# Expert FFN of both layers: gathered-row column layout, half widths on the narrow path, and the PSUM columns read beyond them

A Trainium2 kernel in raw Bass, reviewed for correctness before it was run.

## The reference

~~~python
import numpy as np
import jax
import jax.numpy as jnp
def _softmax(x, axis=-1):
    return jax.nn.softmax(x, axis=axis)
def _gelu(x):
    return jax.nn.gelu(x, approximate=True)
def _silu(x):
    return jax.nn.silu(x)
def _sigmoid(x):
    return jax.nn.sigmoid(x)
def _layernorm(x, axis=-1, eps=1e-05):
    m = jnp.mean(x, axis=axis, keepdims=True)
    v = jnp.var(x, axis=axis, keepdims=True)
    return (x - m) / jnp.sqrt(v + eps)
def _scatter_add(tgt, idx, src, axis=0):
    return tgt.at[idx].add(src)
def _segment_sum(src, seg, n):
    return jax.ops.segment_sum(src, seg, n)
kernel_name = 'mk_xattn_ffn_d2_seqx_r4_8e1316'
def setup_inputs(seed: int=0):
    np.random.seed(seed)
    _w = jnp.asarray
    def _rec_inputs():
        import jax
        import jax.numpy as jnp
        _rk = jax.random.key(seed)
        x = 7.22e-05 + 1 * jax.random.normal(jax.random.fold_in(_rk, 1), (16, 112, 256), jnp.float32)
        _lenS = 112 - jax.random.randint(jax.random.fold_in(_rk, 7), (16,), 0, max(1, 112 // 4) + 1, jnp.int32)
        _lenS2 = 375 - jax.random.randint(jax.random.fold_in(_rk, 8), (16,), 0, max(1, 375 // 4) + 1, jnp.int32)
        _ctx_1024P = jax.random.normal(jax.random.fold_in(_rk, 11), (16, 16, 256), jnp.float32)
        _ctx_1024c = jax.random.dirichlet(jax.random.fold_in(_rk, 511), 0.3 * jnp.ones((16,), jnp.float32), (16, 375))
        _ctx_1024t = jnp.einsum('bsk,bkd->bsd', _ctx_1024c, _ctx_1024P)
        _ctx_1024t = _ctx_1024t * jax.lax.rsqrt(jnp.mean(jnp.square(_ctx_1024t)) + 1e-12) * 0.953939
        ctx_1024 = 4.13588e-05 + 0.999923 * (_ctx_1024t + 0.3 * jax.random.normal(jax.random.fold_in(_rk, 611), (16, 375, 256), jnp.float32))
        _validS = jnp.arange(112)[None, :] < _lenS[:, None]
        _validS2 = jnp.arange(375)[None, :] < _lenS2[:, None]
        _causal = jnp.tril(jnp.ones((112, 112), dtype=bool))
        mask_1x1xSxS2_ff0 = jnp.where(jnp.ones((1, 1, 112, 375), dtype=bool), 0.0, -1000000000.0).astype(jnp.float32)
        mask_BxS_bk1 = jnp.broadcast_to(_validS[:, :], (16, 112))
        return (x, ctx_1024, mask_1x1xSxS2_ff0, mask_BxS_bk1)
    x, ctx_1024, mask_1x1xSxS2_ff0, mask_BxS_bk1 = _rec_inputs()
    def _L0_xattn_setup():
        import jax, jax.numpy as jnp
        import numpy as np
        import math
        B, S, D, H = (4, 512, 256, 16)
        HD = D // H
        key = jax.random.key(seed)
        ks = jax.random.split(key, 7)
        scale = 1.0 / math.sqrt(D)
        return {'q': jax.random.normal(ks[0], (B, S, D), jnp.float32), 'k': jax.random.normal(ks[1], (B, S, D), jnp.float32), 'v': jax.random.normal(ks[2], (B, S, D), jnp.float32), 'mask': jnp.zeros((1, 1, S, S), jnp.float32), 'wq': jax.random.normal(ks[3], (D, D), jnp.float32) * scale, 'wk': jax.random.normal(ks[4], (D, D), jnp.float32) * scale, 'wv': jax.random.normal(ks[5], (D, D), jnp.float32) * scale, 'wo': jax.random.normal(ks[6], (D, D), jnp.float32) * scale}
    _L0_xattn_all = _L0_xattn_setup()
    _L0_xattn_in = {k: v for k, v in _L0_xattn_all.items() if k in ('wq', 'wk', 'wv', 'wo')}
    del _L0_xattn_all
    def _L0_ffn_setup():
        import jax, jax.numpy as jnp
        import numpy as np
        TOP_K = 2
        CAP_FACTOR = 1.25
        def _gelu(x):
            return 0.5 * x * (1.0 + jnp.tanh(jnp.sqrt(2.0 / jnp.pi) * (x + 0.044715 * x ** 3)))
        key = jax.random.key(seed)
        ks = jax.random.split(key, 6)
        B, S, D, F, E = (4, 512, 256, 1024, 8)
        return {'hidden_states': jax.random.normal(ks[0], (B, S, D), dtype=jnp.float32), 'wr': jax.random.normal(ks[1], (E, D), dtype=jnp.float32) * 0.02, 'w1': jax.random.normal(ks[2], (E, D, F), dtype=jnp.float32) * 0.02, 'b1': jnp.zeros((E, F), dtype=jnp.float32), 'w2': jax.random.normal(ks[3], (E, F, D), dtype=jnp.float32) * 0.02, 'b2': jnp.zeros((E, D), dtype=jnp.float32)}
    _L0_ffn_all = _L0_ffn_setup()
    _L0_ffn_in = {k: v for k, v in _L0_ffn_all.items() if k in ('wr', 'w1', 'b1', 'w2', 'b2')}
    del _L0_ffn_all
    def _L1_xattn_setup():
        import jax, jax.numpy as jnp
        import numpy as np
        B, S, D = (16, 512, 256)
        NEG_BIG = 1000000000.0
        key0 = jax.random.key(seed)
        kq, kk, kv, km = jax.random.split(key0, 4)
        query = jax.random.normal(kq, (B, S, D), dtype=jnp.float32)
        key = jax.random.normal(kk, (B, S, D), dtype=jnp.float32)
        value = jax.random.normal(kv, (B, S, D), dtype=jnp.float32)
        mask = jax.random.randint(km, (B, S), 0, 2).astype(jnp.bool_)
        return {'query': query, 'key': key, 'value': value, 'mask': mask}
    _L1_xattn_all = _L1_xattn_setup()
    _L1_xattn_in = {k: v for k, v in _L1_xattn_all.items() if k in ()}
    del _L1_xattn_all
    def _L1_ffn_setup():
        import jax, jax.numpy as jnp
        import numpy as np
        E = 8
        JITTER = 0.01
        def _sparse_mixer_routing(logits):
            top_vals, top_idx = jax.lax.top_k(logits, 2)
            eidx = jnp.arange(logits.shape[-1])
            def _multiplier(thr, base_logits, idx):
                factor = jnp.maximum(jnp.abs(logits), thr)
                mask = (thr - logits) / factor > 2.0 * JITTER
                probs = jax.nn.softmax(jnp.where(mask, -jnp.inf, base_logits), axis=-1)
                return jnp.take_along_axis(probs, idx, axis=-1)
            mult1 = _multiplier(top_vals[:, :1], logits, top_idx[:, :1])
            scat = jnp.where(eidx[None, :] == top_idx[:, :1], -jnp.inf, logits)
            mult2 = _multiplier(top_vals[:, 1:2], scat, top_idx[:, 1:2])
            return (jnp.concatenate([mult1, mult2], axis=-1), top_idx)
        key = jax.random.key(seed)
        ks = jax.random.split(key, 5)
        H, F = (256, 1024)
        scale = 0.02
        return {'hidden_states': jax.random.normal(ks[0], (1, 512, H), jnp.float32), 'gate_w': jax.random.normal(ks[1], (H, E), jnp.float32) * scale, 'w1': jax.random.normal(ks[2], (E, H, F), jnp.float32) * scale, 'w2': jax.random.normal(ks[3], (E, F, H), jnp.float32) * scale, 'w3': jax.random.normal(ks[4], (E, H, F), jnp.float32) * scale}
    _L1_ffn_all = _L1_ffn_setup()
    _L1_ffn_in = {k: v for k, v in _L1_ffn_all.items() if k in ('gate_w', 'w1', 'w2', 'w3')}
    del _L1_ffn_all
    return {'x': x, 'ctx_1024': ctx_1024, 'mask_1x1xSxS2_ff0': mask_1x1xSxS2_ff0, 'mask_BxS_bk1': mask_BxS_bk1, 'L0_xattn_wq': _L0_xattn_in['wq'], 'L0_xattn_wk': _L0_xattn_in['wk'], 'L0_xattn_wv': _L0_xattn_in['wv'], 'L0_xattn_wo': _L0_xattn_in['wo'], 'L0_ffn_wr': _L0_ffn_in['wr'], 'L0_ffn_w1': _L0_ffn_in['w1'], 'L0_ffn_b1': _L0_ffn_in['b1'], 'L0_ffn_w2': _L0_ffn_in['w2'], 'L0_ffn_b2': _L0_ffn_in['b2'], 'L1_ffn_gate_w': _L1_ffn_in['gate_w'], 'L1_ffn_w1': _L1_ffn_in['w1'], 'L1_ffn_w2': _L1_ffn_in['w2'], 'L1_ffn_w3': _L1_ffn_in['w3']}
def reference(x, ctx_1024, mask_1x1xSxS2_ff0, mask_BxS_bk1, L0_xattn_wq, L0_xattn_wk, L0_xattn_wv, L0_xattn_wo, L0_ffn_wr, L0_ffn_w1, L0_ffn_b1, L0_ffn_w2, L0_ffn_b2, L1_ffn_gate_w, L1_ffn_w1, L1_ffn_w2, L1_ffn_w3):
    import jax
    import jax.numpy as jnp
    def _L0_xattn_ref(q, k, v, mask, wq, wk, wv, wo):
        import jax, jax.numpy as jnp
        import numpy as np
        import math
        B, S, D, H = (4, 512, 256, 16)
        HD = D // H
        bsz, seqlen, _ = q.shape
        xq = (q @ wq).reshape(bsz, seqlen, H, HD).transpose(0, 2, 1, 3)
        xk = (k @ wk).reshape(bsz, k.shape[1], H, HD).transpose(0, 2, 1, 3)
        xv = (v @ wv).reshape(bsz, v.shape[1], H, HD).transpose(0, 2, 1, 3)
        scores = jnp.einsum('bhqd,bhkd->bhqk', xq, xk) / math.sqrt(HD)
        scores = scores + mask
        attn = jax.nn.softmax(scores.astype(jnp.float32), axis=-1)
        out = jnp.einsum('bhqk,bhkd->bhqd', attn, xv)
        out = out.transpose(0, 2, 1, 3).reshape(bsz, seqlen, -1)
        return out @ wo
    def _L0_ffn_ref(hidden_states, wr, w1, b1, w2, b2):
        import jax, jax.numpy as jnp
        import numpy as np
        TOP_K = 2
        CAP_FACTOR = 1.25
        def _gelu(x):
            return 0.5 * x * (1.0 + jnp.tanh(jnp.sqrt(2.0 / jnp.pi) * (x + 0.044715 * x ** 3)))
        B, S, D = hidden_states.shape
        E = wr.shape[0]
        x = hidden_states.reshape(-1, D)
        T = x.shape[0]
        logits = x @ wr.T
        vals, idx = jax.lax.top_k(logits, TOP_K)
        sparse = jnp.full((T, E), -jnp.inf, dtype=logits.dtype)
        sparse = sparse.at[jnp.arange(T)[:, None], idx].set(vals)
        gating = jax.nn.softmax(sparse, axis=-1)
        cap = max(8, int(max(1, T * TOP_K // E) * CAP_FACTOR))
        mask = (idx[:, :, None] == jnp.arange(E)).any(axis=1)
        pos = jnp.cumsum(mask.astype(jnp.int32), axis=0) - 1
        keep = mask & (pos < cap)
        slot = jnp.where(keep, pos, cap)
        e_grid = jnp.broadcast_to(jnp.arange(E)[None, :], (T, E))
        t_grid = jnp.broadcast_to(jnp.arange(T)[:, None], (T, E))
        dispatch = jnp.full((E, cap + 1), T, dtype=jnp.int32)
        dispatch = dispatch.at[e_grid, slot].set(t_grid)[:, :cap]
        x_pad = jnp.concatenate([x, jnp.zeros((1, D), x.dtype)], axis=0)
        g_pad = jnp.concatenate([gating, jnp.zeros((1, E), gating.dtype)], axis=0)
        xg = x_pad[dispatch]
        h = _gelu(jnp.einsum('ecd,edf->ecf', xg, w1) + b1[:, None, :])
        y = jnp.einsum('ecf,efd->ecd', h, w2) + b2[:, None, :]
        g = g_pad[dispatch, jnp.arange(E)[:, None]]
        wy = y * g[..., None]
        out = jax.ops.segment_sum(wy.reshape(-1, D), dispatch.reshape(-1), num_segments=T + 1)[:T]
        return out.reshape(B, S, D)
    def _L1_xattn_ref(query, key, value, mask):
        import jax, jax.numpy as jnp
        import numpy as np
        B, S, D = (16, 512, 256)
        NEG_BIG = 1000000000.0
        d = query.shape[-1]
        scale = 1.0 / jnp.sqrt(jnp.asarray(d, dtype=query.dtype))
        e = jnp.einsum('bid,bjd->bij', query, key) * scale
        m = mask.astype(query.dtype)[:, :, None]
        e = e - (1.0 - m) * NEG_BIG
        a = jax.nn.softmax(e, axis=-1)
        return jnp.einsum('bij,bjd->bid', a, value)
    def _L1_ffn_ref(hidden_states, gate_w, w1, w2, w3):
        import jax, jax.numpy as jnp
        import numpy as np
        E = 8
        JITTER = 0.01
        def _sparse_mixer_routing(logits):
            top_vals, top_idx = jax.lax.top_k(logits, 2)
            eidx = jnp.arange(logits.shape[-1])
            def _multiplier(thr, base_logits, idx):
                factor = jnp.maximum(jnp.abs(logits), thr)
                mask = (thr - logits) / factor > 2.0 * JITTER
                probs = jax.nn.softmax(jnp.where(mask, -jnp.inf, base_logits), axis=-1)
                return jnp.take_along_axis(probs, idx, axis=-1)
            mult1 = _multiplier(top_vals[:, :1], logits, top_idx[:, :1])
            scat = jnp.where(eidx[None, :] == top_idx[:, :1], -jnp.inf, logits)
            mult2 = _multiplier(top_vals[:, 1:2], scat, top_idx[:, 1:2])
            return (jnp.concatenate([mult1, mult2], axis=-1), top_idx)
        B, S, H = hidden_states.shape
        x = hidden_states.reshape(-1, H)
        logits = x @ gate_w
        mult, sel = _sparse_mixer_routing(logits)
        w = jnp.sum(mult[:, :, None] * (sel[:, :, None] == jnp.arange(E)[None, None, :]), axis=1)
        h = jax.nn.silu(jnp.einsum('th,ehf->etf', x, w1)) * jnp.einsum('th,ehf->etf', x, w3)
        out = jnp.einsum('etf,efh,te->th', h, w2, w)
        return out.reshape(B, S, H)
    x = x + _L0_xattn_ref(_layernorm(x, axis=-1), ctx_1024, ctx_1024, mask_1x1xSxS2_ff0, L0_xattn_wq, L0_xattn_wk, L0_xattn_wv, L0_xattn_wo)
    x = x + _L0_ffn_ref(_layernorm(x, axis=-1), L0_ffn_wr, L0_ffn_w1, L0_ffn_b1, L0_ffn_w2, L0_ffn_b2)
    x = x + _L1_xattn_ref(_layernorm(x, axis=-1), ctx_1024, ctx_1024, mask_BxS_bk1)
    x = x + _L1_ffn_ref(_layernorm(x, axis=-1), L1_ffn_gate_w, L1_ffn_w1, L1_ffn_w2, L1_ffn_w3)
    return x
_drawn_inputs = setup_inputs
def setup_inputs(seed=0):
    import zlib
    import numpy as np
    out = dict(_drawn_inputs(seed))
    spreads = {'L0_ffn_b1': (0.0, 0.361), 'L0_ffn_b2': (0.0, 0.1)}
    factors = {}
    for name, (base, spread) in spreads.items():
        noise = np.random.default_rng([zlib.crc32(name.encode()), seed]).standard_normal(out[name].shape)
        drawn = base * np.exp(spread * noise) if base else spread * noise
        out[name] = jnp.asarray(drawn.astype(out[name].dtype))
    for name, factor in factors.items():
        out[name] = (out[name] * factor).astype(out[name].dtype)
    return out
~~~

## The kernel before

This version passed the check below.

Parts that the change does not touch are left out, as marked.

~~~python
from contextlib import ExitStack
import concourse.bass as bass
from concourse import mybir
F32 = mybir.dt.float32
F32R = mybir.dt.float32r
I32 = mybir.dt.int32
U8 = mybir.dt.uint8
ALU = mybir.AluOpType
ACT = mybir.ActivationFunctionType
AX = mybir.AxisListType
B, S, D, KEYS = 16, 112, 256, 375
H, HD = 16, 16
E, F = 8, 1024
T = B * S
N = B * H
CAP = 560
NARROW = 448
HALF = 280
ROWS = E * CAP
DUMP = ROWS
CAPX = T
ROWS2 = E * CAPX
RW, RW_ID = 268, 264
KC = 125
KP = 376
NEG_BIG = 1.0e9
EPS = 1e-5
C_ID, C_TRI, C_ONE, C_RANK, C_CAP, C_CAP2, C_I, C_J, C_P, C_N = \
    0, 128, 240, 368, 376, 384, 392, 402, 422, 424
NI, NJ = 10, 20
NR, NR0, NSTG = 10, 1, 4
NCHUNK = 80
XLOADS = ((0, 2), (2, 4), (4, 8), (8, B))
KTERMS, QTERMS = (0, 1, 0), (0, 0, 1)
K_LANDED, Q_LANDED = 16 * 3, 16 * 2 * 3
ROWS_KQ = 96
NPT = 8
NY = 4
# ... lines 39 to 49 left out
def build_kernel(nc, x, ctx_n, ctx_t, mask, bmask, wq, wk, wv, wo, wrt, w1, b1, w2, b2, gw, v1, v2, v3, const, out):
    top = ExitStack()
    with top:
        def sb(name, shape, dt=F32, at=top):
            return at.enter_context(nc.sbuf_tensor(name, shape, dt))
        def sem(name):
            return top.enter_context(nc.semaphore(name))
        def sems(name, n):
            return [sem(f"{name}{i}") for i in range(n)]
        ps = top.enter_context(nc.psum_tensor("ps", [128, 8, 512], F32))
        k_d = nc.dram_tensor("k_scratch", [2, 2 * HD, 2, H // 2, KP], F32)
        q_d = nc.dram_tensor("q_scratch", [2, 2 * HD, 2, H // 2, 2 * S], F32)
        xg_d = nc.dram_tensor("xg_scratch", [ROWS, RW], F32)
        x_d = nc.dram_tensor("x_scratch", [T, D], F32)
        xg2_d = nc.dram_tensor("xg2_scratch", [ROWS2 + 128, RW], F32)
        cst = sb("cst", [128, C_N])
        XF = sb("X", [128, B, D])
        XNF = sb("XN", [128, B, RW])
        X, XN = XF[0:S], XNF[0:S]
# ... lines 69 to 73 left out
        XT = sb("XT", [128, 3, 2, S])
# ... lines 75 to 79 left out
        R = {n: sb("r_" + n, [S, B, E]) for n in ("m", "l2", "pg")}
# ... lines 81 to 85 left out
        toki = sb("toki", [S, B], I32)
        ident = cst[:, C_ID:C_ID + 128]
        ov = {n: sb("o_" + n, [128, *shape], dt) for n, shape, dt in (
            ("n", [E], F32), ("i", [E, NI], F32), ("nb", [E], F32), ("end", [E], F32), ("st", [E], F32),
            ("b", [E], F32), ("c", [E], F32), ("cur", [NJ, E], F32), ("t", [NJ, E], F32), ("row", [NJ], F32),
            ("lim", [NJ], F32), ("ex", [NJ], F32), ("rowi", [NJ], I32), ("exi", [NJ], I32), ("flag", [NJ], I32))}
        WG = sb("WG", [128, NSTG, 1024])
        WH = [sb(f"WH{n}", [128, 1024], F32R) for n in range(NR0)]
        WL = [sb(f"WL{n}", [128, 1024], F32R) for n in range(NR0)]
        B1 = sb("B1", [128, E, 8])
        A = ExitStack()
# ... lines 97 to 100 left out
        CT = sb("CT", [128, 2, 2, KP], at=A)
        CH = sb("CH", [128, 2, KP], F32R, at=A)
        CL = sb("CL", [128, 2, KP], F32R, at=A)
        XH = sb("XH", [128, 2, 2, S], F32R, at=A)
        XL = sb("XL", [128, 2, 2, S], F32R, at=A)
        QHL = sb("QHL", [128, 2, 2, 2 * S], F32R, at=A)
        KHL = sb("KHL", [128, 2, 2, KP], F32R, at=A)
        QH, QL, KH, KL = QHL[:, 0], QHL[:, 1], KHL[:, 0], KHL[:, 1]
        QST = sb("QST", [128, 2, 2, H // 2, 2 * S], F32R, at=A)
        KST = sb("KST", [128, 2, H // 2, KP], F32R, at=A)
        VV = sb("VV", [KC, 2, 3, H, 2 * HD], at=A)
        NS = sb("NS", [S, 4, KEYS], at=A)
        MN = sb("MN", [S, 4], at=A)
        PP = sb("PP", [S, 4, KEYS], at=A)
        PT = sb("PT", [KC, NPT, 3 * S], at=A)
        OT = sb("OT", [128, 2, 8, 32], at=A)
        OS = sb("OS", [128, 2, 8, 1], at=A)
        ON = sb("ON", [128, 8, 2, HD], at=A)
        OR = sb("OR", [128, 2, 128], at=A)
        A.close()
        G = ExitStack()
# ... lines 122 to 124 left out
        def expert_buffers(n):
            at = ExitStack()
            made = [sb(f"{name}{n}", shape, dt, at=at) for name, shape, dt in (
                ("XG", [S, 2, 5, RW], F32), ("XGH", [128, 2, CAP], F32R), ("XGL", [128, 2, CAP], F32R),
                ("HTH", [128, 8, CAP], F32R), ("HTL", [128, 8, CAP], F32R), ("GT", [128, 3, HALF], F32),
                ("YY", [S, NY, D], F32))]
            at.close()
# ... lines 132 to 143 left out
        CN = sb("CN", [KC, 4, 3, D], at=Cx)
        Cx.close()
        ebufs.append(expert_buffers(1))
        G.close()
        W2O, XO, YO = XF[:, 0:8, :], XNF[:, 0, :], XNF[:, 1, 0:D]
        XOT, GO = (XNF[:, n, 0:w].rearrange("p (k s) -> p k s", k=2) for n, w in ((2, 256), (3, 2 * E)))
        HO = XNF[:, 4:8, 0:256].rearrange("p a (b s) -> p a b s", b=2)
        WAF, WBF = (v.rearrange("p a b -> p (a b)")[:, 0:2048] for v in (XF[:, 8:16, :], XNF[:, 8:16, :]))
        WA, WB = (v.rearrange("p (k f) -> p k f", k=2) for v in (WAF, WBF))
        out2 = out.rearrange("b s d -> (b s) d")
        d_cst, d_x0, d_mask_x1, d_small_x2, d_wo = (sem("d_" + n) for n in ("cst", "x0", "mask_x1", "small_x2", "wo"))
        d_wqkv, d_ct = sems("d_wqkv", 3), sems("d_ct", 2)
        d_z, d_z2 = sem("d_z"), sem("d_z2")
# ... lines 157 to 163 left out
        d_qst, d_kst, d_qw, d_kw, stack_z = sems("d_qst", 2), sems("d_kst", 2), sem("d_qw"), sem("d_kw"), sem("stack_z")
        qk_done, min_done, exp_done, pt_done, cp_done, pv_done, pvo_done, orm_done, xadd_done = (sem(n) for n in (
            "qk_done", "min_done", "exp_done", "pt_done", "cp_done", "pv_done", "pvo_done", "orm_done", "xadd_done"))
        var1, rs1, xn1, eps = (sem(n) for n in ("var1", "rs1", "xn1", "eps"))
        var2, rs2, xn2, xt2, lg2 = (sem(n) for n in ("var2", "rs2", "xn2", "xt2", "lg2"))
# ... lines 169 to 171 left out
        d_xg, d_xg_first, d_b2 = sems("d_xg", 2), sems("d_xg_first", 2), sem("d_b2")
        xgh, xgl, h_mm, g_act, hh, hl_dve, hl_pool, y_mm, y_out = ([sem(f"{n}_{l}") for l in (0, 1)] for n in (
            "xgh", "xgl", "h_mm", "g_act", "hh", "hl_dve", "hl_pool", "y_mm", "y_out"))
        g_mul = sem("g_mul")
        d_add0, d_add, y_gated = sems("d_add0", NY), sems("d_add", NY), sem("y_gated")
        d_xd, d_xl, d_c2, d_cn, d_o = sem("d_xd"), sems("d_xl", len(XLOADS)), sems("d_c2", 4), sems("d_cn", 4), sem("d_o")
        var3, rs34, xn3, xt3, sc3, min3, exp3, rc3, pt3, cp3, pv3 = (sem(n) for n in (
            "var3", "rs34", "xn3", "xt3", "sc3", "min3", "exp3", "rc3", "pt3", "cp3", "pv3"))
        res3, var4, xn4, xt4, lg4 = (sem(n) for n in ("res3", "var4", "xn4", "xt4", "lg4"))
        o_n, o_flag = sem("o_n"), sem("o_flag")
        d_ow = sems("d_ow", 5)
        o_xt, o_mm, o_g, o_h, o_h2, o_y = (sem(n) for n in ("o_xt", "o_mm", "o_g", "o_h", "o_h2", "o_y"))
        class Chain:
            n, at, eps = 0, 0, 0
        banks = Banks()
        def wl_of(n):
            return (wl_pool, n // 4 + 1) if n % 4 == 3 else (wl_dve, n // 4 * 3 + n % 4 + 1)
        def ring_free(n):
            m = n - NR
            if m < 4 * E:
                return (h_mm[0], 16 * (m // 4 + 1)) if m % 4 < 2 else (y_mm[0], 5 * (m // 4 + 1))
            m -= 4 * E
            return (h_mm[1], 32 * (m // 6 + 1)) if m % 6 < 4 else (y_mm[1], 5 * (m // 6 + 1))
        def row_done(layer, n):
            return (d_add0, d_add)[layer][n % NY], 16 * (n // NY + 1)
        def stacked(slots, n):
            return slots[n % 2], (K_LANDED if slots is d_kst else Q_LANDED) * (n // 2 + 1)
        def hl_of(gi):
            return gi // 2 + 1, (gi + 1) // 2
        chunk_src = []
        for ex in range(E):
            chunk_src += [w1[ex, k * 128:(k + 1) * 128, :] for k in range(2)]
            chunk_src += [w2[ex, k * 512:(k + 1) * 512, :].rearrange("(k p) f -> p k f", p=128) for k in range(2)]
        for ex in range(E):
            for v in (v1, v3):
                chunk_src += [v[ex, k * 128:(k + 1) * 128, :] for k in range(2)]
            chunk_src += [v2[ex, k * 512:(k + 1) * 512, :].rearrange("(k p) f -> p k f", p=128) for k in range(2)]
        def side_chunk(layer, ex, hf, f):
            if layer == 0 and ex == 0:
                at = {(0, 1): 5, (0, 3): 6, (0, 5): 7, (1, 1): 8, (1, 3): 9}
                return at.get((hf, f))
            n = (4 * ex if layer == 0 else 4 * E + 6 * ex) + 8 + hf
            return n if f == 3 and n < NCHUNK else None
        def chunk(c):
            return WH[c % NR], WL[c % NR]
        def batch_order():
            return [divmod(n, H) for n in range(N + 3 * H)]
        def logits_step(b):
            return divmod(H * (b + 2) + 1 if b < B - 2 else H * (b + 1) + H - 1, H)
        def after_logits(step, n):
            return next((b for b in range(B) if H * logits_step(b)[0] + logits_step(b)[1] + n == H * step[0] + step[1]), None)
        def counts_due(step, n=0):
# ... lines 224 to 230 left out
        flat = lambda v: v.rearrange("p b e -> p (b e)")
        def three(out_ap, pairs, e):
            steps = [(l[i], r[j]) for l, r in pairs for i, j in ((0, 0), (0, 1), (1, 0))]
            for n, (l, r) in enumerate(steps):
                m = e.matmul(out_ap, l, r, start=n == 0, stop=n == len(steps) - 1)
# ... lines 236 to 243 left out
        def pe_x_transposes(e, src, bk):
            for k in range(2):
                t = e.transpose(ps[:, bk, k * S:(k + 1) * S], src[:, k * 128:(k + 1) * 128], ident[0:S, 0:S])
            return t
        def pe_router(e, w, j, bk):
# ... lines 249 to 251 left out
        def pe_counts(e, c, b0, nb, bk, before):
            last = nb == 1 and c == 0
            t = e.matmul(ps[0:S, bk, 0:nb * E], cst[0:S, C_TRI:C_TRI + S], flat(R["m"][:, b0:b0 + nb, :]), start=True, stop=last)
            ones = cst[0:S, C_ONE:C_ONE + S]
            for h in range(nb - 1):
                t = e.matmul(ps[0:S, bk, (h + 1) * E:nb * E], ones,
                             R["m"][:, b0 + h:b0 + h + 1, :].broadcast_to([S, nb - 1 - h, E]), start=False, stop=h == nb - 2 and c == 0)
            if c:
                e.wait_ge(r_ms, before + c)
                t = e.matmul(ps[0:S, bk, 0:nb * E], ones, msum[:, c - 1:c, :].broadcast_to([S, nb, E]), start=False, stop=True)
            return t
        def pe_attention0(e):
# ... lines 264 to 269 left out
            def project_q(p):
# ... lines 271 to 275 left out
                for g in range(2):
                    m = three(ps[:, bk, g * 2 * S:(g + 1) * 2 * S],
                              [((wqh[:, k, g * 128:(g + 1) * 128], wql[:, k, g * 128:(g + 1) * 128]), (xh[:, k, :], xl[:, k, :]))
                               for k in range(2)], e)
                m.then_inc(full(bk), 1)
            def project_k(b, g):
# ... lines 282 to 284 left out
                e.wait_ge(cl_done, b + 1)
                three(ps[:, bk, 0:KP], [((wkh[:, k, g * 128:(g + 1) * 128], wkl[:, k, g * 128:(g + 1) * 128]),
                                         (CH[:, k, :], CL[:, k, :])) for k in range(2)], e).then_inc(full(bk), 1)
            def project_v(b, c):
                bk = pe_bank(e, ("v", b, c), v_done, 3 * b + c + 1)
                if b == 0:
                    e.wait_ge(w_lo, 3)
                three(ps[0:KC, bk, 0:D], [((CH[:, k, c * KC:(c + 1) * KC], CL[:, k, c * KC:(c + 1) * KC]),
                                           (wvh[:, k, :], wvl[:, k, :])) for k in range(2)], e).then_inc(full(bk), 1)
            def project_out(b):
# ... lines 295 to 315 left out
            def head_scores(n):
# ... lines 317 to 321 left out
                if n >= 3:
                    e.wait_ge(min_done, n - 2)
                o = b % 2 * S
                e.matmul(ps[0:S, n % 3, 0:KP], QST[0:ROWS_KQ, b // 2 % 2, up, j, o:o + S], KST[0:ROWS_KQ, b % 2, j, :],
                         start=True, stop=True).then_inc(qk_done, 1)
            def head_transposes(n):
                e.wait_ge(exp_done, n + 1)
                if n >= 2:
                    e.wait_ge(cp_done, n - 1)
                for c in range(3):
                    t = e.transpose(ps[0:KC, 3 + n % 2, c * S:(c + 1) * S], PP[:, n % 4, c * KC:(c + 1) * KC], ident[0:S, 0:S])
                t.then_inc(pt_done, 1)
            def heads_values(n0):
                b, g = n0 // H, n0 % H // 4
                e.wait_ge(cp_done, n0 + 4)
                e.wait_ge(v_done, 3 * b + 3)
                if g == 0:
# ... lines 339 to 380 left out
                    route_logits(after_logits((b, h), 0))
                if counts_due((b, h)) is not None:
                    route_counts(counts_due((b, h)))
        def pe_flags(e, layer):
            bk = pe_bank(e, ("fl", layer), r_fl, layer + 1)
            c = (len(CHUNKS0), len(CHUNKS1))[layer]
            e.wait_ge(r_ms, len(CHUNKS0) * layer + c)
            e.matmul(ps[0:1, bk, 0:E], cst[0:S, C_ONE:C_ONE + 1], msum[:, c - 1, :], start=True, stop=True).then_inc(full(bk), 1)
        def pe_experts(e, layer, between=None):
            base, per, mats = (0, 4, 1) if layer == 0 else (4 * E, 6, 2)
            XG, XGH, XGL, HTH, HTL, GT, YY = ebufs[layer]
            def transposes(ex, c0):
                u, n = ex % 2, min(2, 5 - c0)
                bk = pe_bank(e, ("g", layer, ex, c0), xgl[layer], 3 * ex + c0 // 2 + 1)
                if ex or c0 == 0:
                    e.wait_ge(d_xg[u], 16 * (ex // 2 + 1) + 16 * 4 * layer)
                else:
                    e.wait_ge(d_xg_first[c0 // 2 - 1], 16 * (layer + 1))
                for c in range(c0, c0 + n):
                    for k in range(2):
                        o = (c - c0) * S + k * n * S
                        t = e.transpose(ps[:, bk, o:o + S], XG[:, u, c, k * 128:(k + 1) * 128], ident[0:S, 0:S])
                t.then_inc(full(bk), 1)
            def hidden(ex, hf, width):
                cols = slice(hf * HALF, hf * HALF + width)
                for f in range(8):
                    for w in range(mats):
                        un = ((ex * 2 + hf) * 8 + f) * mats + w
                        bk = un % 4
                        if un >= 4:
                            if layer == 0:
                                e.wait_ge(g_act[0], un - 3)
                            elif w == 0:
                                e.wait_ge(g_act[1], (un - 4) // 2 + 1)
                            else:
                                e.wait_ge(g_mul, (un - 4) // 2 + 1)
                        if layer == 1 and ex == E - 1 and hf == 0 and f < 2:
                            e.wait_ge(o_h, 8)
                        pairs = []
                        for k in range(2):
                            c = base + per * ex + 2 * w + k
                            hi, lo = chunk(c)
                            if hf == 0 and f == 0:
                                e.wait_ge(*wl_of(c))
                            pairs.append(((hi[:, f * 128:(f + 1) * 128], lo[:, f * 128:(f + 1) * 128]), (XGH[:, k, cols], XGL[:, k, cols])))
                        three(ps[:, bk, 0:width], pairs, e).then_inc(h_mm[layer], 1)
            def rows_out(ex, c, full):
                n = 5 * ex + c
                bk = 4 + n % 2
                if n >= 2:
                    e.wait_ge(y_out[layer], n - 1)
                if layer == 1 and ex == E - 1 and c == 0:
                    e.wait_ge(o_y, 1)
                if c == 0:
                    for k in range(2):
                        e.wait_ge(*wl_of(base + per * ex + per - 2 + k))
                if c in (0, 2):
                    by_dve, by_pool = hl_of((ex * 2 + c // 2) * 8 + 7)
                    e.wait_ge(hl_dve[layer], by_dve)
                    e.wait_ge(hl_pool[layer], by_pool)
                pairs = []
                for k in range(8):
                    hi, lo = chunk(base + per * ex + per - 2 + k // 4)
                    o = slice((k % 4) * D, (k % 4 + 1) * D)
                    pairs.append(((HTH[:, k, c * S:(c + 1) * S], HTL[:, k, c * S:(c + 1) * S]), (hi[:, o], lo[:, o])))
                if full:
                    three(ps[0:S, bk, 0:D], pairs, e).then_inc(y_mm[layer], 1)
                else:
                    e.matmul(ps[0:S, bk, 0:D], pairs[7][0][0], pairs[7][1][0], start=True, stop=True).then_inc(y_mm[layer], 1)
            for c0 in (0, 2, 4):
                transposes(0, c0)
            for ex in range(E):
                if ex == 0:
                    e.wait_ge(r_fl, layer + 1)
                e.wait_ge(xgl[layer], 3 * ex + 2)
                hidden(ex, 0, HALF)
                e.wait_ge(xgl[layer], 3 * (ex + 1))
                with e.If(e.value_load(fl[0:1, layer, ex:ex + 1], min_val=0, max_val=1)):
                    hidden(ex, 1, HALF)
                with e.Else():
                    hidden(ex, 1, NARROW - HALF)
                for c in range(4):
                    if ex + 1 < E and c in (0, 2):
                        transposes(ex + 1, c)
                    rows_out(ex, c, True)
                if ex + 1 < E:
                    transposes(ex + 1, 4)
                with e.If(e.value_load(fl[0:1, layer, ex:ex + 1], min_val=0, max_val=1)):
                    rows_out(ex, 4, True)
                with e.Else():
                    rows_out(ex, 4, False)
                if between and ex == E - 2:
                    between()
        def pe_attention1(e):
            def queries(b):
                bk = pe_bank(e, ("x3", b), xt3, b + 1)
                e.wait_ge(xn3, b + 1)
                pe_x_transposes(e, XN[:, b, :], bk).then_inc(full(bk), 1)
            def scores(b):
                e.wait_ge(xt3, b + 1)
                e.wait_ge(d_c2[b % 4], 16 * (b // 4 + 1))
                if b >= 2:
                    e.wait_ge(min3, b - 1)
                for k in range(2):
                    m = e.matmul(ps[0:S, b % 2, 0:KEYS], XT3[:, b % 2, k, :], CT2[:, b % 4, k, :], start=k == 0, stop=k == 1)
                m.then_inc(sc3, 1)
            def transposes(b):
# ... lines 488 to 490 left out
                for c in range(3):
                    t = e.transpose(ps[0:KC, 2 + b % 2, c * S:(c + 1) * S], PP2[:, b % 2, c * KC:(c + 1) * KC], ident[0:S, 0:S])
                t.then_inc(pt3, 1)
            def values(b):
# ... lines 495 to 522 left out
        def pe_overflow_counts(e):
            bk = pe_bank(e, ("ov",), o_n, 1)
            e.wait_ge(r_ms, len(CHUNKS0) + len(CHUNKS1))
            e.matmul(ps[:, bk, 0:E], cst[0:S, C_ONE:C_ONE + 128], msum[:, len(CHUNKS1) - 1, :], start=True, stop=True).then_inc(full(bk), 1)
        def pe_overflow(e, j):
            bk = pe_bank(e, ("ox", j), o_xt, j + 1)
            e.wait_ge(d_ow[3], 16 * (j + 1))
            xv = XO[:, 0:D].rearrange("p (d k) -> p k d", k=2)
            for k in range(2):
                t = e.transpose(ps[:, bk, k * 128:(k + 1) * 128], xv[:, k, :], ident)
            t.then_inc(full(bk), 1)
            e.wait_ge(d_ow[0], 16 * (j + 1))
# ... lines 535 to 576 left out
        def act_attention0(e):
# ... lines 578 to 620 left out
            def head_exp(n):
                e.wait_ge(min_done, n + 1)
                if n >= 4:
                    e.wait_ge(pt_done, n - 3)
                e.activation(PP[:, n % 4, :], NS[:, n % 4, :], ACT.Exp, bias=MN[:, n % 4:n % 4 + 1], scale=-1.0).then_inc(exp_done, 1)
            def head_copy(n):
                e.wait_ge(pt_done, n + 1)
                if n >= NPT:
                    e.wait_ge(pv_done, (n - NPT) // 4 + 1)
                e.activation(PT[:, n % NPT, :], ps[0:KC, 3 + n % 2, 0:3 * S], ACT.Copy).then_inc(cp_done, 1)
            weights_hi(0)
            context_hi(0)
# ... lines 633 to 656 left out
                    v_out(b + 1, (5, 7, 8).index(h))
                if b + 2 < B:
                    if h == 9:
                        context_hi(b + 2)
                    if h in (13, 15):
                        k_hi(b + 2, (h - 13) // 2)
                if b % 2 and b + 3 < B and h in (10, 11):
                    x_hi(b + 3 + h - 10)
                if 1 <= b <= B and h == 14:
                    x2_out(b - 1)
                if after_logits((b, h), 1) is not None:
                    logits_out(after_logits((b, h), 1))
                if counts_due((b, h), 1) is not None:
                    gate_exp(counts_due((b, h), 1))
                if 8 <= b < 8 + NR0 and h == 13:
                    act_weights_hi(e, b - 8)
        def act_experts(e, layer, between=None):
            base, per = (0, 4) if layer == 0 else (4 * E, 6)
            XG, XGH, XGL, HTH, HTL, GT, YY = ebufs[layer]
            def gathered_hi(ex, c0):
                n = min(2, 5 - c0)
                bk = ready(e, ("g", layer, ex, c0))
                if ex:
                    e.wait_ge(h_mm[layer], 16 * (1 + layer) * ex)
                e.activation(XGH[:, :, c0 * S:(c0 + n) * S], ps[:, bk, 0:2 * n * S].rearrange("p (k s) -> p k s", k=2),
                             ACT.Copy).then_inc(xgh[layer], 1)
            def activated(gi):
                ex, f = gi // 16, gi % 8
                e.wait_ge(h_mm[layer], (1 + layer) * gi + 1)
                if gi >= 3:
                    by_dve, by_pool = hl_of(gi - 3)
                    e.wait_ge(hl_dve[layer], by_dve)
                    if by_pool:
                        e.wait_ge(hl_pool[layer], by_pool)
                if layer == 0:
                    e.activation(GT[:, gi % 3, :], ps[:, gi % 4, 0:HALF], ACT.Gelu_apprx_tanh,
                                 bias=B1[:, ex, f:f + 1]).then_inc(g_act[0], 1)
                else:
                    e.activation(GT[:, gi % 3, :], ps[:, 2 * gi % 4, 0:HALF], ACT.Silu).then_inc(g_act[1], 1)
            def rows_gated(ex, c):
                n = 5 * ex + c
                y = YY[:, n % NY, :]
                e.wait_ge(y_out[0], n + 1)
                e.activation(y, y, ACT.Copy, scale=XG[:, ex % 2, c, D + ex:D + ex + 1]).then_inc(y_gated, 1)
            if layer == 0:
                for n in range(NR0, NR0 + NSTG):
                    act_weights_hi(e, n)
                e.wait_ge(d_small_x2, 80)
                e.activation(epsm[:, 0:1], B1[0:S, 0, 0:1], ACT.Gelu_apprx_tanh)
            for c0 in (0, 2, 4):
                gathered_hi(0, c0)
            for ex in range(E):
                for hf in range(2):
                    for f in range(8):
                        activated((ex * 2 + hf) * 8 + f)
                        n = side_chunk(layer, ex, hf, f)
                        if n is not None:
                            act_weights_hi(e, n)
# ... lines 715 to 801 left out
        def dve_top2(e, layer, c, L, second, sel, MX, TQ, nb):
            ranks = cst[0:S, C_RANK:C_RANK + E].unsqueeze(1).broadcast_to([S, nb, E])
            for k, src in enumerate((L, second)):
                one = sel[:, k]
# ... lines 806 to 820 left out
        def dve_lists(e, layer, c):
            b0, nb = (CHUNKS0, CHUNKS1)[layer][c]
            sl = slice(b0, b0 + nb)
            sel, d = R2["sel"][:, :, sl, :], R2["d"][:, :, sl, :]
            m, l2, pg = (R[n][:, sl, :] for n in ("m", "l2", "pg"))
            MX, TQ = mx[:, :, sl, :], tq[:, :, sl, :]
# ... lines 827 to 865 left out
        def dve_gates0(e, c):
# ... lines 867 to 869 left out
            MX, GA = mx[:, :, sl, :], gate[:, :, sl, :]
# ... lines 871 to 942 left out
        def advance(routes, n=1, in_turn=False):
            for _ in range(n):
                for r in list(routes):
                    if r.step(routes):
                        if in_turn:
                            routes.remove(r)
                            routes.append(r)
                        break
        def advance_pairs(routes, n):
# ... lines 952 to 958 left out
        def dve_flags(e, layer):
            bk = ready(e, ("fl", layer))
            e.tensor_scalar(fl[0:1, layer, :], ps[0:1, bk, 0:E], float(NARROW), None, ALU.is_gt).then_inc(r_fl, 1)
        def dve_stats(e, i, b, var_sem):
            dve_step(e.bn_stats(out=st6[:, i, :], in_=X[:, b, :]))
# ... lines 964 to 968 left out
        def dve_attention0(e):
            def weights_lo(i):
                hi, lo = ((wkh, wkl), (wqh, wql), (wvh, wvl))[i]
                e.wait_ge(w_hi, i + 1)
                e.tensor_tensor(lo[:], wst[:, i, :, :], hi[:], ALU.subtract).then_inc(w_lo, 1)
            def context_lo(b):
                e.wait_ge(ch_done, b + 1)
# ... lines 976 to 1000 left out
            def head_min(n):
# ... lines 1002 to 1006 left out
                e.tensor_tensor_reduce(out=NS[:, n % 4, :], in0=ps[0:S, n % 3, 0:KEYS], in1=negm[:], scale=1.0, scalar=3.0e38,
                                       op0=ALU.add, op1=ALU.min, accum_out=MN[:, n % 4:n % 4 + 1]).then_inc(min_done, 1)
            def values_turned(b):
                e.wait_ge(pv_done, 4 * (b + 1))
# ... lines 1011 to 1083 left out
                    if h == 9:
                        x_added(b - 1)
                if after_logits((b, h), 2) is not None and ends_chunk(after_logits((b, h), 2)) is not None:
                    c = ends_chunk(after_logits((b, h), 2))
                    routes += [Route(dve_lists(e, 0, c)), Route(dve_gates0(e, c))]
                if counts_due((b, h), 1) is not None:
                    placed.add(("cs", 0, counts_due((b, h), 1)))
                if counts_due((b, h), 2) is not None:
                    placed.add(("gate", 0, counts_due((b, h), 2)))
                if 8 <= b < 8 + NR0 and h == 14:
                    dve_weights_lo(e, b - 8)
                advance(routes, 2 if n < N else 0 if (b, h) in ((B, 5), (B, 6), (B, 9)) else 4 if n < N + 8 else 12, n >= N)
                if 1 <= b <= B and h == 9 and b == B:
                    dve_normed(e, 2 + (b - 1) % 2, b - 1, rs2, b, xn2)
            while routes:
                advance(routes, 1, True)
        def dve_experts(e, layer, between=None):
            base, per = (0, 4) if layer == 0 else (4 * E, 6)
            XG, XGH, XGL, HTH, HTL, GT, YY = ebufs[layer]
            def lo(n):
                if n % 4 != 3 and n < NCHUNK:
                    dve_weights_lo(e, n)
            def gathered_lo(ex, c0):
                n = min(2, 5 - c0)
                o = slice(c0 * S, (c0 + n) * S)
                bk = 6 + banks.at["g", layer, ex, c0][0]
                e.wait_ge(xgh[layer], 3 * ex + c0 // 2 + 1)
                e.tensor_tensor(XGL[:, :, o], ps[:, bk, 0:2 * n * S].rearrange("p (k s) -> p k s", k=2), XGH[:, :, o],
                                ALU.subtract).then_inc(xgl[layer], 1)
            def halves(gi):
                ex, f = gi // 16, gi % 8
                cols = slice(gi // 8 % 2 * HALF, (gi // 8 % 2 + 1) * HALF)
                g = GT[:, gi % 3, :]
                e.wait_ge(g_act[layer], gi + 1)
                if layer == 1:
                    e.wait_ge(h_mm[1], 2 * gi + 2)
                    e.tensor_tensor(g, ps[:, 2 * gi % 4 + 1, 0:HALF], g, ALU.mult).then_inc(g_mul, 1)
                    e.wait_ge(g_mul, gi + 1)
                if ex:
                    e.wait_ge(y_mm[layer], 5 * ex)
                e.tensor_copy(HTH[:, f, cols], g).then_inc(hh[layer], 1)
                if gi % 2 == 0:
                    e.wait_ge(hh[layer], gi + 1)
                    e.tensor_tensor(HTL[:, f, cols], g, HTH[:, f, cols], ALU.subtract).then_inc(hl_dve[layer], 1)
            def rows_done(ex, c):
                n = 5 * ex + c
                u = ex % 2
                e.wait_ge(y_mm[layer], n + 1)
                if layer == 0:
# ... lines 1133 to 1142 left out
            if layer == 0:
                for d in range(2):
                    e.wait_ge(d_sc[2 * (B - 1) % 8 + d], 16 * 4)
                for n in range(NR0, NR0 + NSTG):
                    lo(n)
            for c0 in (0, 2, 4):
                gathered_lo(0, c0)
            for ex in range(E):
                for hf in range(2):
                    for f in range(8):
                        halves((ex * 2 + hf) * 8 + f)
                        n = side_chunk(layer, ex, hf, f - 2)
                        if n is not None:
                            lo(n)
                last = layer == 0 and ex == E - 1
                for c in range(5):
                    if ex + 1 < E and c in (0, 2, 4):
                        gathered_lo(ex + 1, c)
                    if c < per - 2 and last:
                        lo(base + per * ex + 10 + c)
                    rows_done(ex, c)
                    if c < per - 2 and not last:
                        lo(base + per * ex + 10 + c)
                if between and ex == E - 2:
                    between()
# ... lines 1168 to 1225 left out
        def dve_overflow_table(e):
            cj = cst[:, C_J:C_J + NJ]
            cjb = cj.unsqueeze(2).broadcast_to([128, NJ, E])
            je = lambda v: v.unsqueeze(1).broadcast_to([128, NJ, E])
# ... lines 1230 to 1233 left out
            dve_tt(e, ov["i"][:], ov["n"][:].unsqueeze(2).broadcast_to([128, E, NI]),
                   cst[:, C_I:C_I + NI].unsqueeze(1).broadcast_to([128, E, NI]), ALU.is_gt)
            dve_red(e, ov["nb"][:].unsqueeze(2), ov["i"][:], ALU.add)
            e.wait_ge(rv, Chain.at)
# ... lines 1238 to 1245 left out
            dve_ts(e, ov["ex"][:], ov["ex"][:], float(E - 1), 128.0, ALU.min, ALU.mult)
            dve_ts(e, ov["exi"][:], ov["ex"][:], cst[:, C_P:C_P + 1], None, ALU.add)
            dve_ts(e, ov["b"][:], ov["st"][:], -128.0, None, ALU.mult)
            dve_tt(e, ov["c"][:], ov["n"][:], ov["b"][:], ALU.subtract)
            dve_tt(e, ov["b"][:], ov["b"][:], cst[:, C_CAP2:C_CAP2 + E], ALU.add)
            for dst, v in (("row", "b"), ("lim", "c")):
                dve_tt(e, ov["t"][:], ov["cur"][:], je(ov[v][:]), ALU.mult)
                dve_red(e, ov[dst][:].unsqueeze(2), ov["t"][:], ALU.add)
            dve_ts(e, ov["t"][:, :, 0], cj, 128.0, cst[:, C_P:C_P + 1], ALU.mult, ALU.add)
            dve_ts(e, ov["t"][:, :, 0], ov["t"][:, :, 0], float(CAP), None, ALU.add)
            dve_tt(e, ov["lim"][:], ov["t"][:, :, 0], ov["lim"][:], ALU.is_lt)
# ... lines 1257 to 1343 left out
        def pool_experts(e, layer, between=None):
            base, per = (0, 4) if layer == 0 else (4 * E, 6)
            XG, XGH, XGL, HTH, HTL, GT, YY = ebufs[layer]
            def lo(n):
                if n % 4 == 3 and n < NCHUNK:
                    pool_weights_lo(e, n)
            def halves_lo(gi):
                ex, f = gi // 16, gi % 8
                cols = slice(gi // 8 % 2 * HALF, (gi // 8 % 2 + 1) * HALF)
                e.wait_ge(hh[layer], gi + 1)
                e.tensor_tensor(HTL[:, f, cols], GT[:, gi % 3, :], HTH[:, f, cols], ALU.subtract).then_inc(hl_pool[layer], 1)
            def rows_added(ex, c):
                n = 5 * ex + c
# ... lines 1357 to 1389 left out
        def pool_attention1(e):
            def roots(t):
# ... lines 1392 to 1398 left out
                if t > 2:
                    e.wait_ge(rs34, t - 2)
                e.tensor_scalar(rs[:, cols], st2[:, cols, 1], EPS, None, ALU.add).then_inc(eps, 1)
                Chain.eps += 1
                e.wait_ge(eps, Chain.eps)
                half = epsm[:, 1:2].broadcast_to([S, 2]) if new and old else epsm[:, 1:2]
                e.tensor_tensor(rs[:, cols], rs[:, cols], half, ALU.pow).then_inc(rs34, 1)
            sent = 0
            for t in range(1, B + 9):
# ... lines 1408 to 1456 left out
        def sp_attention0(e):
# ... lines 1458 to 1506 left out
            weights(1)
            e.dma_start(cst[:], const).then_inc(d_cst, 16)
            weights(2)
            context(1)
# ... lines 1511 to 1559 left out
        def sp_experts(e, layer):
            base, per = (0, 4) if layer == 0 else (4 * E, 6)
            XG, XGH, XGL, HTH, HTL, GT, YY = ebufs[layer]
            src, pitch = ((xg_d, CAP), (xg2_d, CAPX))[layer]
            def gathered(ex):
# ... lines 1565 to 1572 left out
                for c0, c1, landed in pieces:
                    e.dma_start(XG[:, u, c0:c1, :], src.ap()[ex * pitch + c0 * S:ex * pitch + c1 * S, :].rearrange("(c p) d -> p c d", p=S)).then_inc(landed, 16)
                if layer == 0:
                    if ex >= 2:
# ... lines 1577 to 1589 left out
            for ex in range(E):
# ... lines 1591 to 1596 left out
                if layer == 0 and ex == E - 1:
                    e.wait_ge(h_mm[0], 16 * E)
                    context_t(e, 0)
                    context_t(e, 1)
# ... lines 1601 to 1696 left out
def kernel(x, ctx_1024, mask_1x1xSxS2_ff0, mask_BxS_bk1, L0_xattn_wq, L0_xattn_wk, L0_xattn_wv, L0_xattn_wo,
# ... lines 1698 to 1713 left out
    aps = [nc.dram_tensor("in_" + n, a.shape, mybir.dt.from_np(a.dtype), kind="ExternalInput").ap()
           for n, a in arrays.items()]
    out = nc.dram_tensor("out_0", (B, S, D), F32, kind="ExternalOutput").ap()
# ... lines 1717 to 1720 left out
~~~

## The change

An expert holding at most 448 rows used to run its hidden layer as halves of 280 and 168 columns. The change places row block 4 in the middle of the 560 columns, so the narrow path becomes two halves of 224 columns, and the first can start once the first two row blocks are split. Each branch now contains both halves and waits only for the blocks it reads. Four small matmuls before layer 0 fill the PSUM columns that the fixed 280-wide activation reads but a narrow first half does not write.

~~~diff
--- before.py
+++ after.py
@@ -195,8 +195,11 @@
         def row_done(layer, n):
             return (d_add0, d_add)[layer][n % NY], 16 * (n // NY + 1)
         def stacked(slots, n):
             return slots[n % 2], (K_LANDED if slots is d_kst else Q_LANDED) * (n // 2 + 1)
+        def row_cols(c, n=1):
+            o = (0, S, 3 * S, 4 * S, 2 * S)[c]
+            return slice(o, o + n * S)
         def hl_of(gi):
             return gi // 2 + 1, (gi + 1) // 2
         chunk_src = []
         for ex in range(E):
@@ -401,9 +404,10 @@
                         o = (c - c0) * S + k * n * S
                         t = e.transpose(ps[:, bk, o:o + S], XG[:, u, c, k * 128:(k + 1) * 128], ident[0:S, 0:S])
                 t.then_inc(full(bk), 1)
             def hidden(ex, hf, width):
-                cols = slice(hf * HALF, hf * HALF + width)
+                c0 = hf * (HALF - width)
+                cols = slice(hf * HALF + c0, hf * HALF + c0 + width)
                 for f in range(8):
                     for w in range(mats):
                         un = ((ex * 2 + hf) * 8 + f) * mats + w
                         bk = un % 4
@@ -422,9 +426,9 @@
                             hi, lo = chunk(c)
                             if hf == 0 and f == 0:
                                 e.wait_ge(*wl_of(c))
                             pairs.append(((hi[:, f * 128:(f + 1) * 128], lo[:, f * 128:(f + 1) * 128]), (XGH[:, k, cols], XGL[:, k, cols])))
-                        three(ps[:, bk, 0:width], pairs, e).then_inc(h_mm[layer], 1)
+                        three(ps[:, bk, c0:c0 + width], pairs, e).then_inc(h_mm[layer], 1)
             def rows_out(ex, c, full):
                 n = 5 * ex + c
                 bk = 4 + n % 2
                 if n >= 2:
@@ -441,25 +445,32 @@
                 pairs = []
                 for k in range(8):
                     hi, lo = chunk(base + per * ex + per - 2 + k // 4)
                     o = slice((k % 4) * D, (k % 4 + 1) * D)
-                    pairs.append(((HTH[:, k, c * S:(c + 1) * S], HTL[:, k, c * S:(c + 1) * S]), (hi[:, o], lo[:, o])))
+                    pairs.append(((HTH[:, k, row_cols(c)], HTL[:, k, row_cols(c)]), (hi[:, o], lo[:, o])))
                 if full:
                     three(ps[0:S, bk, 0:D], pairs, e).then_inc(y_mm[layer], 1)
                 else:
                     e.matmul(ps[0:S, bk, 0:D], pairs[7][0][0], pairs[7][1][0], start=True, stop=True).then_inc(y_mm[layer], 1)
+            if layer == 0:
+                e.wait_ge(min_done, N)
+                e.wait_ge(cp_done, N)
+                for bk in range(4):
+                    e.matmul(ps[:, bk, NARROW // 2:HALF], ident, cst[:, 0:HALF - NARROW // 2], start=True, stop=True)
             for c0 in (0, 2, 4):
                 transposes(0, c0)
             for ex in range(E):
                 if ex == 0:
                     e.wait_ge(r_fl, layer + 1)
-                e.wait_ge(xgl[layer], 3 * ex + 2)
-                hidden(ex, 0, HALF)
-                e.wait_ge(xgl[layer], 3 * (ex + 1))
                 with e.If(e.value_load(fl[0:1, layer, ex:ex + 1], min_val=0, max_val=1)):
+                    e.wait_ge(xgl[layer], 3 * (ex + 1))
+                    hidden(ex, 0, HALF)
                     hidden(ex, 1, HALF)
                 with e.Else():
-                    hidden(ex, 1, NARROW - HALF)
+                    e.wait_ge(xgl[layer], 3 * ex + 1)
+                    hidden(ex, 0, NARROW // 2)
+                    e.wait_ge(xgl[layer], 3 * ex + 2)
+                    hidden(ex, 1, NARROW // 2)
                 for c in range(4):
                     if ex + 1 < E and c in (0, 2):
                         transposes(ex + 1, c)
                     rows_out(ex, c, True)
@@ -677,9 +688,9 @@
                 n = min(2, 5 - c0)
                 bk = ready(e, ("g", layer, ex, c0))
                 if ex:
                     e.wait_ge(h_mm[layer], 16 * (1 + layer) * ex)
-                e.activation(XGH[:, :, c0 * S:(c0 + n) * S], ps[:, bk, 0:2 * n * S].rearrange("p (k s) -> p k s", k=2),
+                e.activation(XGH[:, :, row_cols(c0, n)], ps[:, bk, 0:2 * n * S].rearrange("p (k s) -> p k s", k=2),
                              ACT.Copy).then_inc(xgh[layer], 1)
             def activated(gi):
                 ex, f = gi // 16, gi % 8
                 e.wait_ge(h_mm[layer], (1 + layer) * gi + 1)
@@ -1104,9 +1115,9 @@
                 if n % 4 != 3 and n < NCHUNK:
                     dve_weights_lo(e, n)
             def gathered_lo(ex, c0):
                 n = min(2, 5 - c0)
-                o = slice(c0 * S, (c0 + n) * S)
+                o = row_cols(c0, n)
                 bk = 6 + banks.at["g", layer, ex, c0][0]
                 e.wait_ge(xgh[layer], 3 * ex + c0 // 2 + 1)
                 e.tensor_tensor(XGL[:, :, o], ps[:, bk, 0:2 * n * S].rearrange("p (k s) -> p k s", k=2), XGH[:, :, o],
                                 ALU.subtract).then_inc(xgl[layer], 1)
~~~

## The check

The check is the build for the chip, then a run in the instruction-level simulator with its race detector on. The run must end, and the outputs must be finite and agree with the reference within bounds. The ways it can end:

A. it passes
B. a data race: two accesses to the same memory (SBUF, PSUM or DRAM) that nothing orders, a PSUM bank conflict among them
C. a semaphore race: a wait that different increments can meet, or an increment or clear that is not ordered with a wait and can change what the wait sees
D. deadlock or hang: instructions wait on each other for ever, whether the build finds the cycle, the simulator stops, or the run times out
E. NaN or inf turns up in an output or on the way
F. wrong values: finite, but they differ from the reference by more than the check allows
G. a read of memory that was never written or still holds another tile's data, or an access out of bounds
H. the build refuses the kernel: no space, an operand or instruction that the hardware rules do not allow, or a check of the builder such as low-precision accumulation
I. the chip stops the program with an error

## The review, before the run

**Layout.** `row_cols` maps blocks 0..4 to offsets 0, 112, 336, 448, 224.
- The two-block calls give 0:224 for `c0=0` and 336:560 for `c0=2`. Block 4 takes 224:336.
- `gathered_hi`, `gathered_lo` and `rows_out` all use the map. Gates and row ids still index `XG[:, u, c]`, so block c stays block c.
- Narrow `hidden(ex, 0, 224)` reads 0:224 and writes PSUM 0:224. `hidden(ex, 1, 224)` has `c0 = 56`, reads 336:560 and writes PSUM 56:280. `halves` stores PSUM column j at `hf*280 + j`, so column 56 lands at 336, as required.
- The full path has `c0 = 0` and covers 0:560.

**Waits on `xgl`.** DVE increments it three times per expert.
- Narrow half 0 needs blocks 0 and 1 (3ex+1). Half 1 needs blocks 2 and 3 (3ex+2).
- Full half 0 now touches block 4 and waits 3(ex+1). `transposes(ex, 4)` and both split steps come before this expert's hidden work on every engine, so no cycle forms.

**`HTH`/`HTL` readers.** Blocks 0 and 1 lie in half 0 and are covered by the wait at `c == 0`. Blocks 2 and 3 lie in half 1. Block 4 spans both halves and is read last, after the wait at `c == 2`.

**PSUM columns not written.** ACT still reads `ps[:, gi % 4, 0:HALF]`.
- In a narrow half 0, columns 224:280 are stale. For layer 0, the new matmuls fill them on all 128 partitions of banks 0..3 with 0/1 from the constants.
- In a narrow half 1, columns 0:56 were written by half 0 in the same bank (units 8+f and f share f%4).
- Per the Trainium skill's PSUM page, a starting matmul clears written bits, not data. The old narrow half also read past its width (168:280).
- The garbage reaches only block 4, which a count of at most 448 leaves unused. That block already got a placeholder matmul.

**New matmuls against attention.** Banks 0..2 are read by `head_min`, bank 3 by `head_copy`. `min_done >= N` and `cp_done >= N` cover all 256 heads, each incremented once per head. Other visible users take banks 4 and up. PE has already used `ident`, so the constants have landed. The matmuls carry no increment, but PE completes in order and `h_mm` follows. Both operands are fp32, 128×128 and 128×56, inside one bank.

**Layer 1, first four units.** They have no bank wait of their own. `xgl >= 1` still follows DVE's attention work, and through `xgh` ACT's.

**Reuse of `XGH`/`XGL`.** On the narrow path PE no longer waits directly for 3(ex+1) before the expert's `h_mm` increments.
- Blocks 0..3: ACT waits `h_mm` 16·(1+layer)·ex, which implies 3ex+2 for the earlier expert in its own numbering.
- Block 4: ACT's overwrite for ex+1 waits for `transposes(ex+1, 4)`. PE passed `transposes(ex+1, 2)` before it, whose bank (of 6 and 7) was released by `xgl >= 3ex+3`. DVE's old read is therefore ordered.

**Least trusted place.** SP does `e.wait_ge(h_mm[0], 16 * E)` and then `context_t`, whose destination probably reuses expert buffers.
- Formerly `h_mm` = 128 implied `xgl` = 24. With a narrow last expert PE has directly waited only for 23.
- An indirect path remains. Unit 127 waits `g_act >= 124`. ACT's unit 123 waited `hl_dve` for unit 120.
- DVE issued that after `gathered_lo(7, 4)`, which itself waited on `xgh`. In-order completion on DVE closes it, and the counted waits already assume that order.

**Control flow.** Both branches issue equal `h_mm` increments (8 × mats per half). Weight waits and the `o_h` wait are in both, and `hidden` calls no `pe_bank`, so tracing it twice leaves the bank rotation alone. `r_fl` is waited before the first load of the flag.

**Numerics.** Valid rows keep the same products and summation order.

Chances: A 86%, B 5%, C 1%, D 2%, E 1%, F 2%, G 2%, H 1%, I 0%.

Forecast: A

## The result

The version passed the check. It also gave the right result on a Trainium2 chip.

## An earlier try

An earlier version of this change read memory that it had not written, or went out of bounds:

~~~text
RuntimeError: Attempt to read data for psum tensor ps (id: 1) accessed memory that's partially uninitialized
~~~

From that version to this one:

~~~diff
--- before.py
+++ after.py
@@ -445,18 +445,23 @@
                 pairs = []
                 for k in range(8):
                     hi, lo = chunk(base + per * ex + per - 2 + k // 4)
                     o = slice((k % 4) * D, (k % 4 + 1) * D)
                     pairs.append(((HTH[:, k, row_cols(c)], HTL[:, k, row_cols(c)]), (hi[:, o], lo[:, o])))
                 if full:
                     three(ps[0:S, bk, 0:D], pairs, e).then_inc(y_mm[layer], 1)
                 else:
                     e.matmul(ps[0:S, bk, 0:D], pairs[7][0][0], pairs[7][1][0], start=True, stop=True).then_inc(y_mm[layer], 1)
+            if layer == 0:
+                e.wait_ge(min_done, N)
+                e.wait_ge(cp_done, N)
+                for bk in range(4):
+                    e.matmul(ps[:, bk, NARROW // 2:HALF], ident, cst[:, 0:HALF - NARROW // 2], start=True, stop=True)
             for c0 in (0, 2, 4):
                 transposes(0, c0)
             for ex in range(E):
                 if ex == 0:
                     e.wait_ge(r_fl, layer + 1)
                 with e.If(e.value_load(fl[0:1, layer, ex:ex + 1], min_val=0, max_val=1)):
                     e.wait_ge(xgl[layer], 3 * (ex + 1))
                     hidden(ex, 0, HALF)
                     hidden(ex, 1, HALF)
~~~

## Which parts matter

Each of these was run through the same check:

- the change without its part at lines 426 to 445 (from `three(ps[:, bk, 0:width], pairs, e).then_inc(h_mm[layer], 1)`) of the kernel before: gave wrong values ("output 0 (16, 112, 256): relative error 7.295e-02 (under 2e-2 is asked for); farthest at (14, 39, 96): 0.10833944380283356 for -0.512003481388092")
- the change without its part at lines 450 to 450 (from `for c0 in (0, 2, 4):`) of the kernel before: read memory that it had not written, or went out of bounds ("RuntimeError: Attempt to read data for psum tensor ps (id: 1) accessed memory that's partially uninitialized")
- the change without its part at lines 455 to 461 (from `e.wait_ge(xgl[layer], 3 * ex + 2)`) of the kernel before: failed with a data race ("RaceCondition: Single-core race (core 0) / READ(XGH0) without proper synchronization with prior op WRITE(XGH0) which is Activation instruction #681, but this READ is only synchronized with Activation instructions through #680. / Prior Instruction I-14569 : ACT Activation wait:S[mfull0]>=81 out=[dt.float32r@XGH0_set+224:[[1120, 128], [560, 2], [1, 112]]] in=[dt.float32@ps_set+3072:[[4096, 128], [1, 224]], 0, 1, 0] func=ActivationFunctionType.Copy  update:S[xgh_0]++1")

## Why

**Why a narrow first half can leave columns unwritten.** ACT always reads `ps[:, gi % 4, 0:HALF]` in layer 0, which is 280 columns. A narrow first half now writes only 0:224, where the old first half wrote all 280 in both cases. In the printed attention code, banks 0 to 2 are written as `ps[0:S, n % 3, 0:KP]` and bank 3 as `ps[0:KC, ...]`. Those are 112 and 125 partitions, so columns 224:280 had partitions that nothing visible had written.

The four matmuls `e.matmul(ps[:, bk, NARROW // 2:HALF], ident, ...)` fill them on all 128 partitions with zeros and ones. The earlier try lacked this part, and so did one run with it left out. Both stopped at "accessed memory that's partially uninitialized". The message names no instruction, so the reader is inferred. A full expert would have filled the columns in all four banks, so the error fits a narrow expert coming first.

**What orders the fill.** `head_min` reads banks 0 to 2 and `head_copy` reads banks 3 and 4. `min_done` and `cp_done` each reach `N` = 256 only after the last head. ACT's later read waits for `h_mm`, which a later matmul on the same engine increments. Dropping the two waits alone was not run.

**Column placement.** Block 4 sits at 224:336, so blocks 2 and 3 sit at 336:560. In the narrow second half, `c0` = 280 − 224 = 56, so the source columns start at 280 + 56 = 336. PSUM must also start at 56, because `halves` copies PSUM column j to column 280 + j. With the old `ps[:, bk, 0:width]`, source column 336 would land at 280. `rows_out` must use `row_cols(c)` too, since the old `c * S` reads block 4's place for block 2. The run without this part, which reverted both lines, gave relative error 7.295e-02. It does not say what either line alone would do.

**Waits before the hidden layer.** A 280-wide first half now overlaps block 4 in columns 224:280, so it needs `3 * (ex + 1)`. The narrow halves read 0:224 and 336:560, so `3 * ex + 1` and `3 * ex + 2` suffice. With the old block put back (its waits and its widths of 280 and 168), the run reported a race on `XGH0`. The unordered write is `XGH0_set+224` with 112 columns, which is exactly block 4. The read was ordered only through the ACT instruction before it, #680 against #681.

**Reuse for the next expert.** A narrow expert's PE never reads block 4 of `XGH` or `XGL`. The remaining old reader of block 4 is DVE in `gathered_lo`. PE passes `transposes(ex + 1, 2)` before `transposes(ex + 1, 4)`. With two alternating banks, the former reuses the bank of `("g", layer, ex, 4)`, whose release is `xgl` at 3ex + 3. The body of `pe_bank` is not printed, but the check found no race.

**Block 4's extra values.** When the flag is 0 the count is at most 448, so block 4 holds no used rows. The placeholder matmul in `rows_out` reads `HTH` at 224:336, which `halves` always writes because it stores 280 columns per half.

**Branches.** Both issue 8 × `mats` increments per half, so the `h_mm` totals agree. Two choices for each of 1792 tokens give 3584 rows, a mean of exactly 448 per expert. Unless all counts are equal, some expert takes the full branch. The shown runs do not list the flags.

**Not settled.** The ordering of the first four hidden units of layer 1, and of SP's `context_t` after `h_mm` = 128, depends partly on lines left out. Beyond the review's partial chains, only the passing runs vouch for them.

## On a chip

The chip run is shown and was right. The Trainium skill's PSUM page describes no such stop on unwritten PSUM there: the first kernel in a fresh process reads 0.0, and within a process the data stay as the previous kernel left them, so the version without the fill matmuls might have run unnoticed on a chip (not run). The one chip result does not prove every timing free of a bank collision; for that the argument rests on the waits in the code.

## The review in hindsight

The forecast was right. The deciding steps were the two numeric ones. Column 56 of PSUM was followed to column 336 of `HTH`, and the fixed 280-wide activation read was set against a 224-wide write. "Full half 0 now touches block 4 and waits 3(ex+1)" also fits the race in the run with the old block, whose first half is 280 wide in both cases.

Two flaws are real. The review calls columns 224:280 "stale" in a narrow half 0. The earlier try shows that they were partly never written. The printed attention lines show the likely reason: banks 0 to 2 get only `0:S` partitions. So the fill is what keeps the read legal, not merely a tidier value.

The place named as least trusted, SP's `context_t`, started from a guess about a destination that is not printed. It was then closed by a sound chain through units 127, 123 and 120. The runs with parts left out show that the bank fill, the column mapping and the new branch block are each needed.

The layer 1 line, "`xgl >= 1` still follows DVE's attention work", was stated without a quoted line. The lines it needs are partly left out, so it was trust rather than proof.

## What to carry to other kernels

When a producer is made narrower while its consumer keeps a fixed width, check every column and every partition the consumer still reads: an earlier writer may have covered the columns on fewer partitions. When blocks are permuted inside a buffer, carry the map through each index into that layout, the PSUM offset included, and count again which blocks each wait must cover. Here one run per missing piece gave an uninitialized read, wrong values and a race in turn.
